# A change to a kernel

A Trainium2 kernel in Tile. Each change is traced through the code before it is run; then its result is given, and at the end why.

## The reference

~~~python
import numpy as np
import jax
import jax.numpy as jnp
def _softmax(x, axis=-1):
    return jax.nn.softmax(x, axis=axis)
def _gelu(x):
    return jax.nn.gelu(x, approximate=True)
def _silu(x):
    return jax.nn.silu(x)
def _sigmoid(x):
    return jax.nn.sigmoid(x)
def _layernorm(x, axis=-1, eps=1e-05):
    m = jnp.mean(x, axis=axis, keepdims=True)
    v = jnp.var(x, axis=axis, keepdims=True)
    return (x - m) / jnp.sqrt(v + eps)
def _scatter_add(tgt, idx, src, axis=0):
    return tgt.at[idx].add(src)
def _segment_sum(src, seg, n):
    return jax.ops.segment_sum(src, seg, n)
kernel_name = 'mk_adaln_d1_jaxref_r8_7e6d00'
def setup_inputs(seed: int=0):
    np.random.seed(seed)
    _w = jnp.asarray
    def _L0_attn_setup():
        import jax, jax.numpy as jnp
        import numpy as np
        B, S, D = (8, 256, 128)
        EPS = 1e-07
        def _loc_weights(steps):
            idx = jnp.arange(steps)
            location = jnp.abs(idx[None, :] - idx[:, None]).astype(jnp.float32)
            lw = 1.0 / (location + EPS) * (location != 0).astype(jnp.float32)
            return lw
        key = jax.random.key(seed)
        kx, kw = jax.random.split(key)
        x = jax.random.normal(kx, (B, S, D), dtype=jnp.float32)
        limit = float(np.sqrt(6.0 / (D + D)))
        W = jax.random.uniform(kw, (D, D), dtype=jnp.float32, minval=-limit, maxval=limit)
        b = jnp.zeros((D,), dtype=jnp.float32)
        return {'x': x, 'W': W, 'b': b}
    _L0_attn_in = _L0_attn_setup()
    def _L0_ffn_setup():
        import jax, jax.numpy as jnp
        import numpy as np
        D_MODEL, D_FF, N_EXPERTS, TOP_K = (128, 512, 8, 2)
        BATCH, SEQ = (2, 256)
        key = jax.random.key(seed)
        ks = jax.random.split(key, 10)
        s = 0.02
        return {'x': jax.random.normal(ks[0], (BATCH, SEQ, D_MODEL), jnp.float32), 'Wg': jax.random.normal(ks[1], (D_MODEL, N_EXPERTS), jnp.float32) * s, 'W1': jax.random.normal(ks[2], (N_EXPERTS, D_MODEL, D_FF), jnp.float32) * s, 'b1': jnp.zeros((N_EXPERTS, D_FF), jnp.float32), 'W2': jax.random.normal(ks[3], (N_EXPERTS, D_FF, D_MODEL), jnp.float32) * s, 'b2': jnp.zeros((N_EXPERTS, D_MODEL), jnp.float32), 'Ws1': jax.random.normal(ks[4], (D_MODEL, D_FF), jnp.float32) * s, 'bs1': jnp.zeros((D_FF,), jnp.float32), 'Ws2': jax.random.normal(ks[5], (D_FF, D_MODEL), jnp.float32) * s, 'bs2': jnp.zeros((D_MODEL,), jnp.float32)}
    _L0_ffn_in = _L0_ffn_setup()
    _L0_c = _w((lambda *s: np.random.randn(*s).astype(np.float32) * 0.05)(8, 128))
    _L0_wmod = _w((lambda *s: np.random.randn(*s).astype(np.float32) * 0.05)(128, 6 * 128) * 128 ** (-0.5))
    _d = {'L0_attn_x': _L0_attn_in['x'], 'L0_attn_W': _L0_attn_in['W'], 'L0_attn_b': _L0_attn_in['b'], 'L0_ffn_Wg': _L0_ffn_in['Wg'], 'L0_ffn_W1': _L0_ffn_in['W1'], 'L0_ffn_b1': _L0_ffn_in['b1'], 'L0_ffn_W2': _L0_ffn_in['W2'], 'L0_ffn_b2': _L0_ffn_in['b2'], 'L0_ffn_Ws1': _L0_ffn_in['Ws1'], 'L0_ffn_bs1': _L0_ffn_in['bs1'], 'L0_ffn_Ws2': _L0_ffn_in['Ws2'], 'L0_ffn_bs2': _L0_ffn_in['bs2'], 'L0_c': _L0_c, 'L0_wmod': _L0_wmod}
    _x0 = _d['L0_attn_x']
    _d['L0_attn_x'] = jax.random.normal(jax.random.fold_in(jax.random.key(seed), 1), (8, 1024, 128), dtype=_x0.dtype)
    del _x0
    return _d
def reference(L0_attn_x, L0_attn_W, L0_attn_b, L0_ffn_Wg, L0_ffn_W1, L0_ffn_b1, L0_ffn_W2, L0_ffn_b2, L0_ffn_Ws1, L0_ffn_bs1, L0_ffn_Ws2, L0_ffn_bs2, L0_c, L0_wmod):
    def _L0_attn_ref(x, W, b):
        import jax, jax.numpy as jnp
        import numpy as np
        B, S, D = (8, 256, 128)
        EPS = 1e-07
        def _loc_weights(steps):
            idx = jnp.arange(steps)
            location = jnp.abs(idx[None, :] - idx[:, None]).astype(jnp.float32)
            lw = 1.0 / (location + EPS) * (location != 0).astype(jnp.float32)
            return lw
        steps = x.shape[1]
        x_tran = jnp.matmul(x, W) + b
        weights = jnp.einsum('bsd,btd->bst', x_tran, x)
        lw = _loc_weights(steps)
        weights = jnp.exp(jnp.tanh(weights * lw))
        off_diag = 1.0 - jnp.eye(steps, dtype=weights.dtype)
        weights = weights * off_diag
        weights = weights / (jnp.sum(weights, axis=-1, keepdims=True) + EPS)
        return jnp.matmul(weights, x)
    def _L0_ffn_ref(x, Wg, W1, b1, W2, b2, Ws1, bs1, Ws2, bs2):
        import jax, jax.numpy as jnp
        import numpy as np
        D_MODEL, D_FF, N_EXPERTS, TOP_K = (128, 512, 8, 2)
        BATCH, SEQ = (2, 256)
        B, S, D = x.shape
        xf = x.reshape(B * S, D)
        T = B * S
        logits = xf @ Wg
        top_vals, top_idx = jax.lax.top_k(logits, TOP_K)
        top_w = jax.nn.softmax(top_vals, axis=-1)
        combine = jnp.zeros((T, N_EXPERTS), x.dtype).at[jnp.arange(T)[:, None], top_idx].add(top_w)
        h = jax.nn.relu(jnp.einsum('td,edf->tef', xf, W1) + b1)
        sparse = jnp.einsum('te,tef,efd->td', combine, h, W2)
        sparse = sparse + combine @ b2
        shared = jax.nn.relu(xf @ Ws1 + bs1) @ Ws2 + bs2
        out = sparse + shared
        return out.reshape(B, S, D)
    x = L0_attn_x
    mod = (_silu(L0_c) @ L0_wmod).reshape(L0_c.shape[0], 6, 1, -1)
    sa, ca, ga, sb, cb, gb = (mod[:, 0], mod[:, 1], mod[:, 2], mod[:, 3], mod[:, 4], mod[:, 5])
    ga = (2 * (ga >= 0) - 1) * jnp.maximum(jnp.abs(ga), 0.25)
    gb = (2 * (gb >= 0) - 1) * jnp.maximum(jnp.abs(gb), 0.25)
    h = _layernorm(x, axis=-1) * (1 + ca) + sa
    x = x + ga * _L0_attn_ref(h, L0_attn_W, L0_attn_b)
    h = _layernorm(x, axis=-1) * (1 + cb) + sb
    x = x + gb * _L0_ffn_ref(h, L0_ffn_Wg, L0_ffn_W1, L0_ffn_b1, L0_ffn_W2, L0_ffn_b2, L0_ffn_Ws1, L0_ffn_bs1, L0_ffn_Ws2, L0_ffn_bs2)
    return x
_drawn_inputs = setup_inputs
def setup_inputs(seed=0):
    import zlib
    import numpy as np
    out = dict(_drawn_inputs(seed))
    spreads = {'L0_attn_b': (0.0, 0.8),
     'L0_ffn_b1': (0.0, 0.8),
     'L0_ffn_b2': (0.0, 0.462),
     'L0_ffn_bs1': (0.0, 0.8),
     'L0_ffn_bs2': (0.0, 0.336)}
    factors = {'L0_attn_W': 8.0,
     'L0_ffn_Wg': 2.872,
     'L0_ffn_W1': 5.207,
     'L0_ffn_W2': 4.073,
     'L0_ffn_Ws1': 3.706,
     'L0_ffn_Ws2': 2.849}
    for name, (base, spread) in spreads.items():
        noise = np.random.default_rng([zlib.crc32(name.encode()), seed]).standard_normal(out[name].shape)
        drawn = base * np.exp(spread * noise) if base else spread * noise
        out[name] = jnp.asarray(drawn.astype(out[name].dtype))
    for name, factor in factors.items():
        out[name] = (out[name] * factor).astype(out[name].dtype)
    return out
~~~

## The kernel

This version passes the check below.

~~~python
from contextlib import ExitStack
import concourse.bass as bass
import concourse.tile as tile
from concourse import mybir
from concourse.masks import make_identity
from concourse._compat import with_exitstack
F32 = mybir.dt.float32
F32R = mybir.dt.float32r
BF16 = mybir.dt.bfloat16
I32 = mybir.dt.int32
AF = mybir.ActivationFunctionType
ALU = mybir.AluOpType
AX = mybir.AxisListType
PSUM = bass.MemoryType.PSUM
DRAM = bass.MemoryType.DRAM
LN_EPS = 1e-5
ATT_EPS = 1e-7
FLOOR = 0.25
LOWEST = -3.0e38
MAGIC = 0x5F3759DF
NOWHERE = 1 << 20
@with_exitstack
def kernel_body(
    ctx: ExitStack,
    tc: tile.TileContext,
    x: bass.AP,
    W: bass.AP,
    b_attn: bass.AP,
    Wg: bass.AP,
    W1: bass.AP,
    b1: bass.AP,
    W2: bass.AP,
    b2: bass.AP,
    Ws1: bass.AP,
    bs1: bass.AP,
    Ws2: bass.AP,
    bs2: bass.AP,
    c: bass.AP,
    wmod: bass.AP,
    out: bass.AP,
):
    nc = tc.nc
    B, S, D = x.shape
    E, _, DFF = W1.shape
    P = 128
    K = 2
    assert D == P
    NB = S // P
    H = 512
    NH = S // H
    HB = H // P
    FC = DFF // P
    G = 256
    GB = G // P
    NTOK = B * S
    CAP = NTOK + G
    NT = (NTOK * K + E * (G - 1)) // G
    R = D + 2
    NROW = E * CAP + G
    O_B1, O_W2 = 2 * DFF, 2 * DFF + FC
    O_B2 = O_W2 + FC * D
    WR = O_B2 + D
    PE, POOL = mybir.EngineType.PE, mybir.EngineType.Pool
    const = ctx.enter_context(tc.tile_pool(name="const", bufs=1))
    p1 = ctx.enter_context(tc.tile_pool(name="p1", bufs=1))
    p2 = ctx.enter_context(tc.tile_pool(name="p2", bufs=2))
    p3 = ctx.enter_context(tc.tile_pool(name="p3", bufs=3))
    p4 = ctx.enter_context(tc.tile_pool(name="p4", bufs=4))
    p8 = ctx.enter_context(tc.tile_pool(name="p8", bufs=8))
    small = ctx.enter_context(tc.tile_pool(name="small", bufs=2))
    dram = ctx.enter_context(tc.tile_pool(name="dram", bufs=1, space=DRAM))
    ps_mm = ctx.enter_context(tc.tile_pool(name="ps_mm", bufs=3, space=PSUM))
    ps_av = ctx.enter_context(tc.tile_pool(name="ps_av", bufs=3, space=PSUM))
    ps_tp = ctx.enter_context(tc.tile_pool(name="ps_tp", bufs=2, space=PSUM))
    def bank_mm(name: str):
        return ps_mm.tile([P, H], F32, tag="mm", name=name)
    def bank_av(name: str):
        return ps_av.tile([P, H], F32, tag="av", name=name)
    def bank_tp(name: str):
        return ps_tp.tile([P, H], F32, tag="tp", name=name)
    rows_d = dram.tile([NROW, R], F32, name="rows_d")
    res_d = dram.tile([NTOK * K, D], F32, name="res_d")
    wblk_d = dram.tile([E * P, WR], F32, name="wblk_d")
    mod_d = dram.tile([B, 6 * D], F32, name="mod_d")
    wblk_v = wblk_d.rearrange("(e p) c -> e p c", p=P)
    NV = E * FC + FC + 1 + B
    R_BS1, R_BA, R_C = E * FC, E * FC + FC, E * FC + FC + 1
    vrows = const.tile([NV, P], F32, name="vrows")
    nc.scalar.dma_start(vrows[R_C:NV, :], c)
    nc.scalar.dma_start(vrows[0:R_BS1, :], b1.rearrange("e (f p) -> (e f) p", p=P))
    nc.scalar.dma_start(vrows[R_BS1:R_BA, :], bs1.rearrange("(f p) -> f p", p=P))
    nc.scalar.dma_start(vrows[R_BA:R_C, :], b_attn.rearrange("(o p) -> o p", o=1))
    x1s = [const.tile([P, NB, D], F32, name=f"x1_{b}") for b in range(B)]
    def load_x(b: int):
        nc.sync.dma_start(x1s[b], x[b].rearrange("(n p) d -> p n d", p=P))
    load_x(0)
    wmod_sb = p4.tile([P, 6 * D], F32, tag="wt", name="wmod_sb")
    nc.sync.dma_start(wmod_sb, wmod)
    W_sb = p4.tile([P, D], F32, tag="sh", name="W_sb")
    nc.scalar.dma_start(W_sb, W)
    ident = const.tile([P, P], F32, name="ident")
    make_identity(nc, ident)
    offdiag = const.tile([P, P], F32, name="offdiag")
    nc.gpsimd.memset(offdiag, 1.0)
    nc.gpsimd.affine_select(
        out=offdiag,
        in_=offdiag,
        compare_op=ALU.not_equal,
        fill=0.0,
        base=0,
        pattern=[[-1, P]],
        channel_multiplier=1,
    )
    LOFF = S - P
    LN = LOFF + S
    lw = const.tile([P, LN], F32, name="lw")
    off_i = p3.tile([P, LN], I32, tag="big", name="off_i")
    nc.gpsimd.iota(off_i, pattern=[[1, LN]], base=-LOFF, channel_multiplier=-1)
    off = p3.tile([P, LN], F32, tag="big", name="off")
    nc.vector.tensor_copy(off, off_i)
    nc.vector.scalar_tensor_tensor(off, off, -1.0, off, op0=ALU.mult, op1=ALU.max)
    nc.vector.tensor_scalar_add(lw, off, ATT_EPS)
    nc.vector.reciprocal(lw, lw)
    nc.vector.scalar_tensor_tensor(lw, off, 0.0, lw, op0=ALU.not_equal, op1=ALU.mult)
    pcol = bank_tp("pcol")
    nc.tensor.transpose(pcol[:, :NV], vrows, ident[:NV, :NV])
    cols = const.tile([P, NV], F32, name="cols")
    nc.vector.tensor_copy(cols, pcol[:, :NV])
    siluT = const.tile([P, B], F32, name="siluT")
    nc.scalar.activation(siluT, cols[:, R_C:NV], AF.Exp, scale=-1.0)
    nc.vector.tensor_scalar_add(siluT, siluT, 1.0)
    nc.vector.reciprocal(siluT, siluT)
    nc.vector.tensor_mul(siluT, siluT, cols[:, R_C:NV])
    def floored(g, sgn):
        nc.vector.tensor_scalar(sgn, g, 0.0, 2.0, op0=ALU.is_ge, op1=ALU.mult)
        nc.vector.tensor_scalar_add(sgn, sgn, -1.0)
        nc.vector.scalar_tensor_tensor(g, g, -1.0, g, op0=ALU.mult, op1=ALU.max)
        nc.vector.scalar_tensor_tensor(g, g, FLOOR, sgn, op0=ALU.max, op1=ALU.mult)
    mrow = p3.tile([B, 6, D], F32, tag="hid", name="mrow")
    for j in range(2):
        pm = bank_tp(f"pm_{j}")
        nc.tensor.matmul(
            pm[:B, : 3 * D],
            siluT,
            wmod_sb[:, 3 * j * D : 3 * (j + 1) * D],
            start=True,
            stop=True,
        )
        nc.vector.tensor_copy(
            mrow[:, 3 * j : 3 * (j + 1), :].rearrange("b j d -> b (j d)"),
            pm[:B, : 3 * D],
        )
    msgn = p4.tile([B, D], F32, tag="sh", name="msgn")
    for j in (1, 4):
        nc.vector.tensor_scalar_add(mrow[:, j, :], mrow[:, j, :], 1.0)
    for j in (2, 5):
        floored(mrow[:, j, :], msgn)
    nc.sync.dma_start(mod_d, mrow.rearrange("b j d -> b (j d)"))
    mods = {}
    def load_mod(b: int):
        t = p2.tile([P, 5, D], F32, tag="mod", name=f"mod_{b}")
        nc.sync.dma_start(
            t.rearrange("p j d -> p (j d)"), mod_d[b, 0 : 5 * D].partition_broadcast(P)
        )
        mods[b] = t
    load_mod(0)
    gb = const.tile([P, B, D], F32, name="gb")
    nc.sync.dma_start(gb, mod_d[:, 5 * D : 6 * D].partition_broadcast(P))
    def split(hi, lo, src):
        nc.scalar.copy(hi, src)
        nc.vector.tensor_sub(lo, src, hi.bitcast(F32))
    W_hi = const.tile([P, D], F32R, name="W_hi")
    W_lo = const.tile([P, D], F32R, name="W_lo")
    split(W_hi, W_lo, W_sb)
    def normalize(dst, src, kind: str, name: str):
        st = small.tile([P, NB, nc.vector.BN_STATS_DIM], F32, tag=f"st{kind}", name=f"st_{name}")
        mv = small.tile([P, NB, nc.vector.BN_AGGR_DIM], F32, tag=f"mv{kind}", name=f"mv_{name}")
        for i in range(NB):
            nc.vector.bn_stats(st[:, i, :], src[:, i, :])
            nc.vector.bn_aggr(mv[:, i, :], st[:, i, :])
        v = small.tile([P, NB], F32, tag=f"v{kind}", name=f"v_{name}")
        nc.vector.tensor_scalar_add(v, mv[:, :, 1], LN_EPS)
        y = small.tile([P, NB], F32, tag=f"y{kind}", name=f"y_{name}")
        a = small.tile([P, NB], F32, tag=f"a{kind}", name=f"a_{name}")
        yi, vi = y.bitcast(I32), v.bitcast(I32)
        nc.vector.tensor_scalar(yi, vi, 1, None, op0=ALU.arith_shift_right)
        nc.vector.tensor_scalar(yi, yi, -1, MAGIC, op0=ALU.mult, op1=ALU.add)
        for _ in range(3):
            nc.vector.tensor_mul(a, y, y)
            nc.vector.scalar_tensor_tensor(a, a, -0.5, v, op0=ALU.mult, op1=ALU.mult)
            nc.vector.scalar_tensor_tensor(y, a, 1.5, y, op0=ALU.add, op1=ALU.mult)
        nc.vector.scalar_tensor_tensor(
            a, mv[:, :, 0], -1.0, y, op0=ALU.mult, op1=ALU.mult
        )
        for i in range(NB):
            nc.scalar.activation(
                dst[:, i, :],
                src[:, i, :],
                AF.Identity,
                bias=a[:, i : i + 1],
                scale=y[:, i : i + 1],
            )
    def transposed(hi, lo, src, name: str):
        n = hi.shape[-1] // P
        for g in range(0, n, HB):
            m = min(HB, n - g)
            pt = bank_tp(f"pt_{name}_{g}")
            for i in range(m):
                nc.tensor.transpose(pt[:, i * P : (i + 1) * P], src(g + i), ident)
            part = slice(g * P, (g + m) * P)
            split(hi[:, part], lo[:, part], pt[:, : m * P])
    def product3(acc, a_hi, a_lo, b_hi, b_lo):
        nc.tensor.matmul(acc, a_hi, b_hi, start=True, stop=False)
        nc.tensor.matmul(acc, a_hi, b_lo, start=False, stop=False)
        nc.tensor.matmul(acc, a_lo, b_hi, start=False, stop=True)
    hs, hTs, qTs, pavs, wts, openers = {}, {}, {}, {}, {}, {}
    QB = 3
    def norm1(b: int):
        mod = mods[b]
        h = p2.tile([P, NB, D + 1], F32, tag="h", name=f"h_{b}")
        hd = h[:, :, 0:D]
        nc.gpsimd.memset(h[:, :, D : D + 1], 1.0)
        normalize(hd, x1s[b], "a", f"a{b}")
        nc.gpsimd.tensor_mul(hd, hd, mod[:, 1:2, :].to_broadcast([P, NB, D]))
        nc.gpsimd.tensor_add(hd, hd, mod[:, 0:1, :].to_broadcast([P, NB, D]))
        hs[b] = h
    def turn_h(b: int):
        h = hs[b]
        hT = p1.tile([P, 2, S], F32R, tag="hT", name=f"hT_{b}")
        transposed(hT[:, 0, :], hT[:, 1, :], lambda i: h[:, i, 0:D], f"h{b}")
        hTs[b] = hT
    def queries(b: int):
        hT = hTs[b]
        qT = p1.tile([P, 2, S], F32R, tag="qT", name=f"qT_{b}")
        for g in range(NH):
            q = slice(g * H, (g + 1) * H)
            pq = bank_mm(f"pq_{b}_{g}")
            product3(pq, W_hi, W_lo, hT[:, 0, q], hT[:, 1, q])
            ba = cols[:, R_BA : R_BA + 1]
            nc.scalar.activation(qT[:, 0, q], pq, AF.Identity, bias=ba)
            nc.vector.scalar_tensor_tensor(
                qT[:, 1, q],
                pq,
                ba,
                qT[:, 0, q].bitcast(F32),
                op0=ALU.add,
                op1=ALU.subtract,
            )
        qTs[b] = qT
    def scores(b: int, n: int):
        hT, qT = hTs[b], qTs[b]
        wt = p4.tile([P, S], F32, tag="wt", name=f"wt_{b}_{n}")
        keys = slice(n * P, (n + 1) * P)
        for g in range(NH):
            q = slice(g * H, (g + 1) * H)
            psc = bank_mm(f"psc_{b}_{n}_{g}")
            product3(psc, hT[:, 0, keys], hT[:, 1, keys], qT[:, 0, q], qT[:, 1, q])
            l0 = g * H - n * P + LOFF
            nc.vector.tensor_mul(wt[:, q], psc, lw[:, l0 : l0 + H])
        nc.scalar.activation(wt, wt, AF.Tanh)
        nc.scalar.activation(wt, wt, AF.Exp)
        nc.vector.tensor_mul(wt[:, keys], wt[:, keys], offdiag)
        wts[b, n] = wt
    def attend(b: int, n: int):
        h, wt = hs[b], wts.pop((b, n))
        if n == 0:
            pavs[b] = [bank_av(f"pav_{b}_{i}") for i in range(0, NB, QB)]
        for i in range(NB):
            o = (i % QB) * (D + 1)
            opens = n == 0 and i % QB == 0
            with ExitStack() as after:
                if n == 0 and not opens:
                    after.enter_context(tc.issue_after(openers[b, i // QB]))
                mm = nc.tensor.matmul(
                    pavs[b][i // QB][:, o : o + D + 1],
                    wt[:, i * P : (i + 1) * P],
                    h[:, n, :],
                    start=opens,
                    stop=(n == NB - 1 and i in (QB - 1, 2 * QB - 1, NB - 1)),
                )
            if opens:
                openers[b, i // QB] = mm.ins
    def attended(b: int):
        mod, x1 = mods[b], x1s[b]
        for j, pa in enumerate(pavs.pop(b)):
            m = min(QB, NB - j * QB)
            pv = pa[:, : m * (D + 1)].rearrange("p (i d) -> p i d", d=D + 1)
            den = small.tile([P, QB], F32, tag="den", name=f"den_{b}_{j}")
            nc.vector.tensor_scalar_add(den[:, :m], pv[:, :, D], ATT_EPS)
            nc.vector.reciprocal(den[:, :m], den[:, :m])
            av = p4.tile([P, QB, D], F32, tag="sh", name=f"av_{b}_{j}")
            for i in range(m):
                nc.vector.scalar_tensor_tensor(
                    av[:, i, :],
                    pv[:, i, 0:D],
                    den[:, i : i + 1],
                    mod[:, 2, :],
                    op0=ALU.mult,
                    op1=ALU.mult,
                )
            xp = x1[:, j * QB : j * QB + m, :]
            nc.vector.tensor_add(xp, xp, av[:, :m, :])
    Wgx = const.tile([P, 2, E], F32R, name="Wgx")
    ws1 = const.tile([P, 2, DFF], F32R, name="ws1")
    ws2 = const.tile([P, FC, D], F32, name="ws2")
    rank = const.tile([P, NB, E], F32, name="rank")
    ecap = const.tile([P, NB, E], F32, name="ecap")
    before = const.tile([P, P], BF16, name="before")
    ones = const.tile([P, P], BF16, name="ones")
    cum = const.tile([P, 2, NB + 1, E], BF16, name="cum")
    bs2x = const.tile([2, G], F32R, name="bs2x")
    ones2 = const.tile([2, P], F32R, name="ones2")
    pad = const.tile([P, GB, R], F32, name="pad")
    first = const.tile([P, E], F32, name="first")
    wrow = const.tile([P, E], F32, name="wrow")
    upto = const.tile([P, E, E], F32, name="upto")
    t_f = const.tile([P, 1], F32, name="t_f")
    def row_group(ins):
        tc.add_to_no_dep_group("rows", ins)
    def row_writer(ins):
        tc.declare_no_dep(ins, group="rows", reason="each writes rows of its own")
        row_group(ins)
    def iota_f32(dst, pattern, base, mult, name: str):
        t = p4.tile(list(dst.shape), I32, tag="sh", name=name)
        nc.gpsimd.iota(t, pattern=pattern, base=base, channel_multiplier=mult)
        nc.vector.tensor_copy(dst, t)
    def routing_constants():
        Wg_sb = p4.tile([P, E], F32, tag="sh", name="Wg_sb")
        nc.sync.dma_start(Wg_sb, Wg)
        split(Wgx[:, 0, :], Wgx[:, 1, :], Wg_sb)
        iota_f32(rank, [[0, NB], [-1, E]], E, 0, "rank_i")
        iota_f32(ecap, [[0, NB], [CAP, E]], 0, 0, "ecap_i")
        iota_f32(first, [[CAP, E]], -E * CAP, G, "first_i")
        iota_f32(wrow, [[P, E]], 0, 0, "wrow_i")
        iota_f32(t_f, [[0, 1]], 0, 1, "t_i")
        nc.gpsimd.memset(upto, 1.0)
        nc.gpsimd.affine_select(
            out=upto,
            in_=upto,
            compare_op=ALU.is_ge,
            fill=0.0,
            base=0,
            pattern=[[1, E], [-1, E]],
            channel_multiplier=0,
        )
        nc.gpsimd.memset(ones, 1.0)
        nc.gpsimd.affine_select(
            out=before,
            in_=ones,
            compare_op=ALU.is_gt,
            fill=0.0,
            base=0,
            pattern=[[1, P]],
            channel_multiplier=-1,
        )
        nc.gpsimd.memset(cum, 0.0)
        nc.gpsimd.memset(pad, 0.0)
        nc.gpsimd.memset(pad.bitcast(I32)[:, :, D : D + 1], NOWHERE)
        w = nc.sync.dma_start(
            rows_d[E * CAP : NROW, :].rearrange("(p n) d -> p n d", n=GB), pad
        )
        row_writer(w.ins)
    def mixture_constants():
        w1f = p4.tile([P, DFF], F32, tag="sh", name="ws1_f")
        nc.sync.dma_start(w1f, Ws1)
        split(ws1[:, 0, :], ws1[:, 1, :], w1f)
        nc.sync.dma_start(ws2, Ws2.rearrange("(f p) d -> p f d", p=P))
        nc.gpsimd.memset(ones2.bitcast(F32), 1.0)
        bf = p4.tile([1, G], F32, tag="sh", name="bs2_f")
        for i in range(GB):
            nc.sync.dma_start(
                bf[:, i * D : (i + 1) * D], bs2.rearrange("(o d) -> o d", o=1)
            )
        blo = p4.tile([1, G], F32R, tag="sh", name="bs2_lo")
        split(bs2x[0:1, :], blo, bf)
        nc.sync.dma_start(bs2x[1:2, :].bitcast(F32), blo.bitcast(F32))
        nc.sync.dma_start(
            wblk_v[:, :, O_B1:O_W2].rearrange("e p f -> p e f"),
            cols[:, 0:R_BS1].rearrange("p (e f) -> p e f", f=FC),
        )
        for e in range(E):
            nc.sync.dma_start(
                wblk_v[e, :, O_W2:O_B2].rearrange("p (f d) -> p f d", d=D),
                W2[e].rearrange("(f p) d -> p f d", p=P),
            )
            nc.sync.dma_start(wblk_v[e, :, O_B2:WR], b2[e].partition_broadcast(P))
            f = p4.tile([P, DFF], F32, tag="sh", name=f"w1f_{e}")
            nc.sync.dma_start(f, W1[e])
            s = p3.tile([P, 2, DFF], F32R, tag="hid", name=f"w1s_{e}")
            split(s[:, 0, :], s[:, 1, :], f)
            nc.sync.dma_start(
                wblk_v[e, :, 0:O_B1], s.rearrange("p j f -> p (j f)").bitcast(F32)
            )
    def first_of_largest(v, name: str):
        m = small.tile([P, NB], F32, tag=f"m{name[0]}", name=f"m_{name}")
        nc.vector.tensor_reduce(m, v, AX.X, ALU.max)
        oh = small.tile([P, NB, E], F32, tag=f"oh{name[0]}", name=f"oh_{name}")
        nc.vector.tensor_tensor(
            oh, v, m.unsqueeze(2).to_broadcast([P, NB, E]), ALU.is_equal
        )
        nc.vector.tensor_mul(oh, oh, rank)
        r = small.tile([P, NB], F32, tag="r", name=f"r_{name}")
        nc.vector.tensor_reduce(r, oh, AX.X, ALU.max)
        nc.vector.tensor_tensor(
            oh, oh, r.unsqueeze(2).to_broadcast([P, NB, E]), ALU.is_equal
        )
        return m, oh
    h2Ts, sts, lgTs, picks, plis = {}, {}, {}, {}, {}
    def norm2(b: int):
        mod = mods[b]
        st = p1.tile([P, NB, K, R], F32, tag="stage", name=f"stage_{b}")
        hd = st[:, :, 0, 0:D]
        normalize(hd, x1s[b], "f", f"f{b}")
        nc.vector.tensor_mul(hd, hd, mod[:, 4:5, :].to_broadcast([P, NB, D]))
        nc.vector.tensor_add(hd, hd, mod[:, 3:4, :].to_broadcast([P, NB, D]))
        nc.scalar.copy(st[:, :, 1, 0:D], hd)
        nc.gpsimd.iota(
            st.bitcast(I32)[:, :, :, D],
            pattern=[[K * P, NB], [1, K]],
            base=b * S * K,
            channel_multiplier=K,
        )
        sts[b] = st
    def turn_m(b: int):
        st = sts[b]
        h2T = p3.tile([P, 2, S], F32R, tag="big", name=f"h2T_{b}")
        transposed(h2T[:, 0, :], h2T[:, 1, :], lambda i: st[:, i, 0, 0:D], f"m{b}")
        h2Ts[b] = h2T
    def logits(b: int):
        h2T = h2Ts[b]
        lgTs[b] = []
        for g in range(NH):
            q = slice(g * H, (g + 1) * H)
            pgT = bank_tp(f"pgT_{b}_{g}")[: 2 * E, :]
            for j in range(2):
                nc.tensor.matmul(
                    pgT,
                    Wgx.rearrange("p j e -> p (j e)"),
                    h2T[:, j, q],
                    start=(j == 0),
                    stop=(j == 1),
                )
            lg = p4.tile([2 * E, H], F32, tag="sh", name=f"lgT_{b}_{g}")
            nc.scalar.copy(lg, pgT)
            lgTs[b].append(lg)
    def pick(b: int):
        lgT = lgTs.pop(b)
        plg = bank_tp(f"plg_{b}")[:, : NB * 2 * E].rearrange("p (n e) -> p n e", e=2 * E)
        for i in range(NB):
            nc.tensor.transpose(
                plg[:, i, :],
                lgT[i // HB][:, (i % HB) * P : (i % HB + 1) * P],
                ident[: 2 * E, : 2 * E],
            )
        lg = small.tile([P, NB, E], F32, tag="lg", name=f"lg_{b}")
        nc.scalar.copy(lg, plg[:, :, E : 2 * E])
        nc.vector.tensor_add(lg, plg[:, :, 0:E], lg)
        m1, oh1 = first_of_largest(lg, f"1_{b}")
        nc.vector.scalar_tensor_tensor(lg, oh1, LOWEST, lg, op0=ALU.mult, op1=ALU.add)
        m2, oh2 = first_of_largest(lg, f"2_{b}")
        ohs = small.tile([P, NB, E], BF16, tag="ohs", name=f"ohs_{b}")
        nc.vector.tensor_add(ohs, oh1, oh2)
        cm, nx = cum[:, b % 2], cum[:, (b + 1) % 2]
        for i in range(NB):
            nc.vector.tensor_add(cm[:, i + 1, :], cm[:, i, :], ohs[:, i, :])
        nc.vector.tensor_copy(nx[:, 0, :], cm[:, NB, :])
        st = sts[b]
        w1, w2 = st[:, :, 0, D + 1], st[:, :, 1, D + 1]
        nc.vector.tensor_sub(m2, m2, m1)
        nc.scalar.activation(m2, m2, AF.Exp)
        nc.vector.tensor_scalar_add(m1, m2, 1.0)
        nc.vector.reciprocal(w1, m1)
        nc.vector.tensor_mul(w2, m2, w1)
        picks[b] = oh1, oh2, ohs
    def place(b: int):
        oh1, oh2, ohs = picks.pop(b)
        cm = cum[:, b % 2]
        ppl = bank_tp(f"ppl_{b}")[:, : NB * E]
        nc.tensor.matmul(
            ppl, before, ohs.rearrange("p n e -> p (n e)"), start=True, stop=False
        )
        nc.tensor.matmul(
            ppl, ones, cm[:, 0:NB, :].rearrange("p n e -> p (n e)"), start=False, stop=True
        )
        pl = small.tile([P, NB, E], F32, tag="pl", name=f"pl_{b}")
        nc.vector.tensor_add(pl, ppl.rearrange("p (n e) -> p n e", e=E), ecap)
        plf = small.tile([P, NB, K], F32, tag="plf", name=f"plf_{b}")
        pk = small.tile([P, NB, E], F32, tag="pk", name=f"pk_{b}")
        for k, oh in enumerate((oh1, oh2)):
            nc.vector.tensor_mul(pk, pl, oh)
            nc.vector.tensor_reduce(plf[:, :, k], pk, AX.X, ALU.add)
        pli = small.tile([P, NB, K], I32, tag="pli", name=f"pli_{b}")
        nc.vector.tensor_copy(pli, plf)
        plis[b] = pli
    def scatter(b: int, blocks):
        st, pli = sts[b], plis[b]
        for i in blocks:
            for k in range(K):
                s = nc.gpsimd.indirect_dma_start(
                    out=rows_d,
                    out_offset=bass.IndirectOffsetOnAxis(ap=pli[:, i, k : k + 1], axis=0),
                    in_=st[:, i, k, :],
                    in_offset=None,
                    bounds_check=NROW - 1,
                    oob_is_err=False,
                )
                row_writer(s.ins)
    def full_tiles(b: int):
        return max(0, -((E * (G - 1) - K * S * (b + 1)) // G))
    tabs, started = {}, {}
    tile_stage = []
    def table(b: int, n: int):
        last = b == B - 1
        assert n <= P
        pn = bank_tp(f"pn_{b}")[:, :E]
        nc.tensor.matmul(pn, ones, cum[:, (b + 1) % 2, 0, :], start=True, stop=True)
        def vec(tag: str, dt=F32, w: int = E):
            return small.tile([P, w], dt, tag=f"t_{tag}", name=f"t_{tag}_{b}")
        cnt = vec("cnt")
        nc.vector.tensor_copy(cnt, pn)
        if last:
            ends = vec("ends", I32)
            nc.vector.tensor_add(ends, cnt, ecap[:, 0, :])
            for e in range(E):
                r = nc.sync.value_load(
                    ends[0:1, e : e + 1], min_val=e * CAP, max_val=e * CAP + NTOK
                )
                w = nc.sync.dma_start(
                    rows_d[bass.ds(r, G), :].rearrange("(p n) d -> p n d", n=GB), pad
                )
                row_writer(w.ins)
        ni = vec("ni", I32)
        nc.vector.tensor_scalar_add(ni, cnt, float(G - 1 if last else 0))
        nc.vector.tensor_scalar(
            ni, ni, G.bit_length() - 1, None, op0=ALU.arith_shift_right
        )
        left = vec("left")
        nc.vector.tensor_copy(left, ni)
        done = started.get("done")
        if done is not None:
            nc.vector.tensor_sub(left, left, done)
        ee = small.tile([P, E, E], F32, tag="t_ee", name=f"t_ee_{b}")
        nc.vector.tensor_mul(ee, upto, left.unsqueeze(1).to_broadcast([P, E, E]))
        end = vec("end")
        nc.vector.tensor_reduce(end, ee, AX.X, ALU.add)
        beg = vec("beg")
        nc.vector.tensor_sub(beg, end, left)
        here, past = vec("here"), vec("past")
        nc.vector.tensor_scalar(here, beg, t_f, None, op0=ALU.is_le)
        nc.vector.tensor_scalar(past, end, t_f, None, op0=ALU.is_le)
        nc.vector.tensor_sub(here, here, past)
        row = vec("row")
        if done is None:
            nc.vector.tensor_scalar_mul(row, beg, -1.0)
        else:
            nc.vector.tensor_sub(row, done, beg)
        nc.vector.scalar_tensor_tensor(
            row, row, float(G), first, op0=ALU.mult, op1=ALU.add
        )
        nc.vector.tensor_mul(row, row, here)
        sel = vec("sel", F32, 2)
        nc.vector.tensor_reduce(sel[:, 0:1], row, AX.X, ALU.add)
        nc.vector.tensor_scalar_add(sel[:, 0:1], sel[:, 0:1], float(E * CAP))
        nc.vector.tensor_mul(here, here, wrow)
        nc.vector.tensor_reduce(sel[:, 1:2], here, AX.X, ALU.add)
        tt = vec("tt", I32, 2)
        nc.vector.tensor_copy(tt, sel)
        if not last:
            new = vec("new")
            nc.vector.tensor_scalar(new, beg, -1.0, float(n), op0=ALU.mult, op1=ALU.add)
            nc.vector.scalar_tensor_tensor(
                new, new, 0.0, left, op0=ALU.max, op1=ALU.min
            )
            if done is not None:
                nc.vector.tensor_add(new, new, done)
            started["done"] = new
        for i in range(n):
            tabs[len(tile_stage)] = tt, i
            tile_stage.append(b)
    xrs, wbs, rhTs, hids = {}, {}, {}, {}
    XR = [(p8, "xr")] * 8
    WB = [(p3, "wb")] * 3
    XR_END = XR + [(p2, "h")] * 2
    WB_END = WB + [(p1, "hT"), (p1, "qT"), (p1, "stage")]
    def fetch_rows(t: int):
        tt, i = tabs[t]
        r = nc.sync.value_load(tt[i : i + 1, 0:1], min_val=0, max_val=E * CAP)
        bufs = XR_END if tile_stage[t] == B - 1 else XR
        pool, tag = bufs[t % len(bufs)]
        xr = pool.tile([P, GB, R], F32, tag=tag, name=f"xr_{t}")
        w = nc.sync.dma_start(
            xr, rows_d[bass.ds(r, G), :].rearrange("(p n) d -> p n d", n=GB)
        )
        row_group(w.ins)
        xrs[t] = xr
    def fetch_weights(t: int):
        tt, i = tabs[t]
        r = nc.sync.value_load(tt[i : i + 1, 1:2], min_val=0, max_val=(E - 1) * P)
        bufs = WB_END if tile_stage[t] == B - 1 else WB
        pool, tag = bufs[t % len(bufs)]
        wb = pool.tile([P, WR], F32R, tag=tag, name=f"wb_{t}")
        nc.sync.dma_start(wb.bitcast(F32), wblk_d[bass.ds(r, P), :])
        wbs[t] = wb
    def turn(t: int):
        hT = p4.tile([P, 2, G], F32R, tag="rhT", name=f"rhT_{t}")
        xr = xrs[t]
        transposed(hT[:, 0, :], hT[:, 1, :], lambda i: xr[:, i, 0:D], f"r{t}")
        rhTs[t] = hT
    def up(name: str, w, hT_hi, hT_lo, bias):
        hid = p3.tile([P, FC, G], F32, tag="hid", name=f"hid_{name}")
        for f in range(0, FC, 2):
            pu = bank_mm(f"pu_{name}_{f}").rearrange("p (k g) -> p k g", k=2)
            for k in range(2):
                fs = slice((f + k) * P, (f + k + 1) * P)
                product3(pu[:, k, :], w[:, 0, fs], w[:, 1, fs], hT_hi, hT_lo)
            for k in range(2):
                nc.scalar.activation(
                    hid[:, f + k, :], pu[:, k, :], AF.Relu, bias=bias(f + k)
                )
        return hid
    def down(acc, hid, w, opened: bool):
        for i in range(GB):
            o = slice(i * P, (i + 1) * P)
            for f in range(FC):
                nc.tensor.matmul(
                    acc[:, o],
                    hid[:, f, o],
                    w[:, f, :],
                    start=(f == 0 and not opened),
                    stop=(f == FC - 1 and (i == GB - 1 or not opened)),
                )
    def up_routed(t: int):
        hT, wb = rhTs.pop(t), wbs[t]
        hids[t] = up(
            f"r{t}",
            wb[:, 0:O_B1].rearrange("p (j f) -> p j f", j=2),
            hT[:, 0, :],
            hT[:, 1, :],
            lambda f: wb.bitcast(F32)[:, O_B1 + f : O_B1 + f + 1],
        )
    def down_routed(t: int):
        xr, hid, wf = xrs.pop(t), hids.pop(t), wbs.pop(t).bitcast(F32)
        pd = bank_tp(f"pd_r{t}")[:, :G]
        down(pd, hid, wf[:, O_W2:O_B2].rearrange("p (f d) -> p f d", d=D), False)
        y = p3.tile([P, GB, D], F32, tag="ry", name=f"ry_{t}")
        nc.vector.tensor_add(
            y,
            pd.rearrange("p (i d) -> p i d", d=D),
            wf[:, O_B2:WR].unsqueeze(1).to_broadcast([P, GB, D]),
        )
        nc.vector.tensor_mul(
            y, y, xr[:, :, D + 1 : D + 2].to_broadcast([P, GB, D])
        )
        for i in range(GB):
            s = nc.gpsimd.indirect_dma_start(
                out=res_d,
                out_offset=bass.IndirectOffsetOnAxis(
                    ap=xr.bitcast(I32)[:, i, D : D + 1], axis=0
                ),
                in_=y[:, i, :],
                in_offset=None,
                bounds_check=NTOK * K - 1,
                oob_is_err=False,
            )
            tc.declare_no_dep(s.ins, group="res", reason="each writes rows of its own")
            tc.add_to_no_dep_group("res", s.ins)
    def up_shared(b: int, r: int):
        h2T = h2Ts[b]
        q = slice(r * G, (r + 1) * G)
        hids[b, r] = up(
            f"s{b}_{r}",
            ws1,
            h2T[:, 0, q],
            h2T[:, 1, q],
            lambda f: cols[:, R_BS1 + f : R_BS1 + f + 1],
        )
    def down_shared(b: int, r: int):
        pd = bank_tp(f"pd_s{b}_{r}")[:, :G]
        nc.tensor.matmul(pd, ones2, bs2x, start=True, stop=False)
        down(pd, hids.pop((b, r)), ws2, True)
        t = p3.tile([P, GB, D], F32, tag="ry", name=f"sh_{b}_{r}")
        nc.vector.tensor_mul(
            t,
            pd.rearrange("p (i d) -> p i d", d=D),
            gb[:, b : b + 1, :].to_broadcast([P, GB, D]),
        )
        xp = x1s[b][:, r * GB : (r + 1) * GB, :]
        nc.gpsimd.tensor_add(xp, xp, t)
    units = []
    at = {"unit": 0, "rows": 0, "weights": 0, "turn": 0, "down": 0}
    def share(b: int):
        units.extend((b, r) for r in range(S // G))
    def tiles(n: int):
        k = sum(1 for u in units if isinstance(u, int))
        units.extend(range(k, k + n))
    def ahead(what: str, upto: int, do, ready):
        while at[what] < min(upto, len(units)):
            u = units[at[what]]
            if isinstance(u, int):
                if not ready(u):
                    break
                do(u)
            at[what] += 1
    def fetch():
        i = at["unit"]
        ahead("rows", i + 5, fetch_rows, lambda t: t in tabs)
        ahead("weights", i + 4, fetch_weights, lambda t: t in tabs)
    def fill(n: int):
        for _ in range(n):
            i = at["unit"]
            fetch()
            ahead("turn", i + 3, turn, lambda t: t in xrs)
            if i < len(units):
                u = units[i]
                up_routed(u) if isinstance(u, int) else up_shared(*u)
                at["unit"] += 1
            if at["down"] < i:
                u = units[at["down"]]
                down_routed(u) if isinstance(u, int) else down_shared(*u)
                at["down"] += 1
    def combine(b: int):
        x1 = x1s[b]
        y = p3.tile([P, NB, K, D], F32, tag="big", name=f"res_{b}")
        src = res_d[b * S * K : (b + 1) * S * K, :]
        nc.sync.dma_start(
            y.rearrange("p n k d -> p n (k d)"),
            src.rearrange("(n p k) d -> p n (k d)", p=P, k=K),
        )
        u = y[:, :, 0, :]
        nc.gpsimd.tensor_add(u, u, y[:, :, 1, :])
        nc.vector.tensor_mul(u, u, gb[:, b : b + 1, :].to_broadcast([P, NB, D]))
        nc.vector.tensor_add(u, u, x1)
        nc.sync.dma_start(out[b].rearrange("(n p) d -> p n d", p=P), u)
    with tc.manual_schedule(engines={PE, POOL}):
        norm1(0)
        turn_h(0)
        queries(0)
        routing_constants()
        mixture_constants()
        sent = 0
        for b in range(B):
            if b + 1 < B:
                load_x(b + 1)
                load_mod(b + 1)
            if b >= 2:
                share(b - 2) if b < B - 1 else None
            steps = {}
            if b:
                late = 2 if b <= 2 else 0
                steps = {
                    0: [norm2],
                    2 + late: [turn_m],
                    3 + late: [logits],
                    4 + late: [pick],
                    5 + late: [place],
                }
            rate = 0 if b < 2 else (0.5 if b == 2 else 1.3)
            owed = 0.0
            for n in range(NB + 2):
                if n < NB:
                    scores(b, n)
                if n == NB and b + 1 < B:
                    turn_h(b + 1)
                if n == NB + 1 and b + 1 < B:
                    queries(b + 1)
                if n >= 2:
                    attend(b, n - 2)
                if n == 1 and b >= 3:
                    k = full_tiles(b - 2) - sent
                    table(b - 2, k)
                    tiles(k)
                    sent += k
                for f in steps.get(n, ()):
                    f(b - 1)
                if n == 3 and b + 1 < B:
                    norm1(b + 1)
                if b and n >= 7:
                    scatter(b - 1, range((n - 7) * 3, min(NB, (n - 6) * 3)))
                owed += rate
                fill(int(owed))
                owed -= int(owed)
            attended(b)
        b = B - 1
        norm2(b)
        k = full_tiles(b - 1) - sent
        table(b - 1, k)
        tiles(k)
        sent += k
        fill(4)
        turn_m(b)
        fill(1)
        logits(b)
        fill(1)
        pick(b)
        fill(2)
        place(b)
        scatter(b, range(NB))
        fill(len(units) - at["unit"])
        table(b, NT - sent)
        tiles(NT - sent)
        for b in range(B - 3, B):
            share(b)
        fill(len(units) + 1 - at["unit"])
        for b in range(B):
            combine(b)
_INS = [
    "L0_attn_x",
    "L0_attn_W",
    "L0_attn_b",
    "L0_ffn_Wg",
    "L0_ffn_W1",
    "L0_ffn_b1",
    "L0_ffn_W2",
    "L0_ffn_b2",
    "L0_ffn_Ws1",
    "L0_ffn_bs1",
    "L0_ffn_Ws2",
    "L0_ffn_bs2",
    "L0_c",
    "L0_wmod",
]
_OUTS = [((8, 1024, 128), "float32")]
def kernel(**inputs):
    import numpy as _np
    import concourse.bacc as _bacc
    import concourse.tile as _tile
    from concourse import mybir as _mybir
    from concourse.bass_utils import run_bass_kernel_spmd as _run
    nc = _bacc.Bacc("TRN2", target_bir_lowering=False, num_devices=1)
    arrays, args = {}, []
    for name in _INS:
        a = _np.ascontiguousarray(inputs[name])
        arrays[f"in_{name}_dram"] = a
        args.append(nc.dram_tensor(f"in_{name}_dram", a.shape, _mybir.dt.from_np(a.dtype), kind="ExternalInput").ap())
    for i, (shape, dtype) in enumerate(_OUTS):
        dt = _mybir.dt.from_np(_np.dtype(dtype))
        args.append(nc.dram_tensor(f"out_{i}_dram", shape, dt, kind="ExternalOutput").ap())
    with _tile.TileContext(nc) as tc:
        kernel_body(tc, *args)
    r = _run(nc, [arrays], core_ids=[0])
    got = tuple(r.results[0][f"out_{i}_dram"] for i in range(len(_OUTS)))
    return got[0]
~~~

## The check

Each version is built for the chip and then run in the instruction-level simulator with its race detector on. The run must end, and the outputs must be finite and agree with the reference within bounds. A version can fail by a data race, a semaphore race, a deadlock, NaN or inf, wrong values, a read of memory that it has not written, or a refusal by the build. The simulator fills memory that was never written with NaN and refuses most reads of bytes that still belong to an earlier tile. Tile gives a tile its slot at its first write; tiles of one tag take their slots in the order in which the code first writes them, while other ready work may be reordered; a deadlock over slots is found when the kernel is built.

## Change 1, to the kernel above

~~~diff
--- before.py
+++ after.py
@@ -82,6 +82,8 @@
     res_d = dram.tile([NTOK * K, D], F32, name="res_d")
     wblk_d = dram.tile([E * P, WR], F32, name="wblk_d")
     mod_d = dram.tile([B, 6 * D], F32, name="mod_d")
+    lw1_d = dram.tile([2 * S], F32, name="lw1_d")
+    lwx_d = dram.tile([P * 2 * S], F32, name="lwx_d")
     wblk_v = wblk_d.rearrange("(e p) c -> e p c", p=P)
     NV = E * FC + FC + 1 + B
     R_BS1, R_BA, R_C = E * FC, E * FC + FC, E * FC + FC + 1
@@ -113,15 +115,26 @@
     )
     LOFF = S - P
     LN = LOFF + S
-    lw = const.tile([P, LN], F32, name="lw")
-    off_i = p3.tile([P, LN], I32, tag="big", name="off_i")
-    nc.gpsimd.iota(off_i, pattern=[[1, LN]], base=-LOFF, channel_multiplier=-1)
-    off = p3.tile([P, LN], F32, tag="big", name="off")
+    LW = 2 * S
+    LC = LW // P
+    off_i = p4.tile([P, LC], I32, tag="sh", name="off_i")
+    nc.gpsimd.iota(off_i, pattern=[[1, LC]], base=-S, channel_multiplier=LC)
+    off = p4.tile([P, LC], F32, tag="sh", name="off")
+    lw1 = p4.tile([P, LC], F32, tag="sh", name="lw1")
     nc.vector.tensor_copy(off, off_i)
     nc.vector.scalar_tensor_tensor(off, off, -1.0, off, op0=ALU.mult, op1=ALU.max)
-    nc.vector.tensor_scalar_add(lw, off, ATT_EPS)
-    nc.vector.reciprocal(lw, lw)
-    nc.vector.scalar_tensor_tensor(lw, off, 0.0, lw, op0=ALU.not_equal, op1=ALU.mult)
+    nc.vector.tensor_scalar_add(lw1, off, ATT_EPS)
+    nc.vector.reciprocal(lw1, lw1)
+    nc.vector.scalar_tensor_tensor(lw1, off, 0.0, lw1, op0=ALU.not_equal, op1=ALU.mult)
+    nc.scalar.dma_start(lw1_d.rearrange("(p c) -> p c", c=LC), lw1)
+    nc.scalar.dma_start(
+        lwx_d.rearrange("(p w) -> p w", w=LW), lw1_d.partition_broadcast(P)
+    )
+    lw = const.tile([P, LN], F32, name="lw")
+    nc.scalar.dma_start(
+        lw,
+        lwx_d[P : P + P * (LW - 1)].rearrange("(p w) -> p w", w=LW - 1)[:, 0:LN],
+    )
     pcol = bank_tp("pcol")
     nc.tensor.transpose(pcol[:, :NV], vrows, ident[:NV, :NV])
     cols = const.tile([P, NV], F32, name="cols")
@@ -136,6 +149,13 @@
         nc.vector.tensor_scalar_add(sgn, sgn, -1.0)
         nc.vector.scalar_tensor_tensor(g, g, -1.0, g, op0=ALU.mult, op1=ALU.max)
         nc.vector.scalar_tensor_tensor(g, g, FLOOR, sgn, op0=ALU.max, op1=ALU.mult)
+    sbc = p4.tile([P, P], F32, tag="sh", name="sbc")
+    nc.vector.tensor_copy(sbc, siluT[:, 0:1].to_broadcast([P, P]))
+    pm0 = bank_tp("pm0")[:, : 2 * D]
+    nc.tensor.matmul(pm0, sbc, wmod_sb[:, 0 : 2 * D], start=True, stop=True)
+    mod0 = p4.tile([P, 2, D], F32, tag="sh", name="mod0")
+    nc.vector.tensor_copy(mod0[:, 0, :], pm0[:, 0:D])
+    nc.vector.tensor_scalar_add(mod0[:, 1, :], pm0[:, D : 2 * D], 1.0)
     mrow = p3.tile([B, 6, D], F32, tag="hid", name="mrow")
     for j in range(2):
         pm = bank_tp(f"pm_{j}")
@@ -216,13 +236,14 @@
     hs, hTs, qTs, pavs, wts, openers = {}, {}, {}, {}, {}, {}
     QB = 3
     def norm1(b: int):
-        mod = mods[b]
+        mod = mods[b] if b else mod0
+        eng = nc.gpsimd if b else nc.vector
         h = p2.tile([P, NB, D + 1], F32, tag="h", name=f"h_{b}")
         hd = h[:, :, 0:D]
         nc.gpsimd.memset(h[:, :, D : D + 1], 1.0)
         normalize(hd, x1s[b], "a", f"a{b}")
-        nc.gpsimd.tensor_mul(hd, hd, mod[:, 1:2, :].to_broadcast([P, NB, D]))
-        nc.gpsimd.tensor_add(hd, hd, mod[:, 0:1, :].to_broadcast([P, NB, D]))
+        eng.tensor_mul(hd, hd, mod[:, 1:2, :].to_broadcast([P, NB, D]))
+        eng.tensor_add(hd, hd, mod[:, 0:1, :].to_broadcast([P, NB, D]))
         hs[b] = h
     def turn_h(b: int):
         h = hs[b]
@@ -408,7 +429,7 @@
     h2Ts, sts, lgTs, picks, plis = {}, {}, {}, {}, {}
     def norm2(b: int):
         mod = mods[b]
-        st = p1.tile([P, NB, K, R], F32, tag="stage", name=f"stage_{b}")
+        st = p2.tile([P, NB, K, R], F32, tag="stage", name=f"stage_{b}")
         hd = st[:, :, 0, 0:D]
         normalize(hd, x1s[b], "f", f"f{b}")
         nc.vector.tensor_mul(hd, hd, mod[:, 4:5, :].to_broadcast([P, NB, D]))
@@ -581,7 +602,7 @@
     XR = [(p8, "xr")] * 8
     WB = [(p3, "wb")] * 3
     XR_END = XR + [(p2, "h")] * 2
-    WB_END = WB + [(p1, "hT"), (p1, "qT"), (p1, "stage")]
+    WB_END = WB + [(p1, "hT"), (p1, "qT"), (p2, "stage"), (p2, "stage")]
     def fetch_rows(t: int):
         tt, i = tabs[t]
         r = nc.sync.value_load(tt[i : i + 1, 0:1], min_val=0, max_val=E * CAP)
@@ -731,6 +752,8 @@
         nc.vector.tensor_mul(u, u, gb[:, b : b + 1, :].to_broadcast([P, NB, D]))
         nc.vector.tensor_add(u, u, x1)
         nc.sync.dma_start(out[b].rearrange("(n p) d -> p n d", p=P), u)
+    quota = {1: 2, 2: 4, 3: 8, 4: 10, 5: 10, 6: 10, 7: 8}
+    held = {3: 6, 4: 6, 5: 6, 6: 7, 7: 7}
     with tc.manual_schedule(engines={PE, POOL}):
         norm1(0)
         turn_h(0)
@@ -742,20 +765,16 @@
             if b + 1 < B:
                 load_x(b + 1)
                 load_mod(b + 1)
-            if b >= 2:
-                share(b - 2) if b < B - 1 else None
-            steps = {}
-            if b:
-                late = 2 if b <= 2 else 0
-                steps = {
-                    0: [norm2],
-                    2 + late: [turn_m],
-                    3 + late: [logits],
-                    4 + late: [pick],
-                    5 + late: [place],
-                }
-            rate = 0 if b < 2 else (0.5 if b == 2 else 1.3)
-            owed = 0.0
+            steps = {4: turn_m, 5: logits, 6: pick, 7: place} if b else {}
+            if b == 1:
+                share(0)
+                share(1)
+            elif 3 <= b < B - 1:
+                tiles(held[b])
+                share(b - 1)
+            elif b == B - 1:
+                tiles(held[b])
+            lo = 8 if b == 1 else 0
             for n in range(NB + 2):
                 if n < NB:
                     scores(b, n)
@@ -765,28 +784,33 @@
                     queries(b + 1)
                 if n >= 2:
                     attend(b, n - 2)
+                if n == 0 and b:
+                    norm2(b - 1)
                 if n == 1 and b >= 3:
                     k = full_tiles(b - 2) - sent
                     table(b - 2, k)
-                    tiles(k)
                     sent += k
-                for f in steps.get(n, ()):
-                    f(b - 1)
+                if n in steps:
+                    steps[n](b - 1)
                 if n == 3 and b + 1 < B:
                     norm1(b + 1)
-                if b and n >= 7:
-                    scatter(b - 1, range((n - 7) * 3, min(NB, (n - 6) * 3)))
-                owed += rate
-                fill(int(owed))
-                owed -= int(owed)
+                if b and n >= 8:
+                    scatter(b - 1, range((n - 8) * 3, (n - 7) * 3))
+                if b > 1 and n == 0:
+                    scatter(b - 2, range(6, NB))
+                if b and n >= lo:
+                    m = NB + 2 - lo
+                    k = quota[b] * (n - lo + 1) // m - quota[b] * (n - lo) // m
+                    fill(k)
             attended(b)
         b = B - 1
         norm2(b)
+        scatter(b - 1, range(6, NB))
         k = full_tiles(b - 1) - sent
         table(b - 1, k)
-        tiles(k)
         sent += k
-        fill(4)
+        tiles(sent - sum(1 for u in units if isinstance(u, int)))
+        fill(5)
         turn_m(b)
         fill(1)
         logits(b)
~~~

### Trace

1. The hunks in order:
 - DRAM tiles `lw1_d` (2048 floats) and `lwx_d` (262144 floats).
 - `lw` built through those tiles; `off_i`, `off`, `lw1` use tag "sh".
 - `sbc`, `pm0`, `mod0`: a modulation of batch 0 by a broadcast matmul.
 - `norm1`: batch 0 uses `mod0` and the vector engine.
 - `stage` moves from p1 to p2; `WB_END` lists it twice.
 - `quota` and `held` tables.
 - The batch loop: new `steps`, `share`, `tiles`, `scatter` and `fill` placement.
 - The tail: remaining scatter, `tiles(sent - ...)`, `fill(5)`.

2. Does the new `lw` hold the same numbers? S=1024, LW=2048, LC=16. Flat element j of `lw1_d` holds the weight of |j-1024|. `lwx_d` repeats it 128 times. The read takes flat index 128 + p*2047 + w, which is row p, column 128-p+w. For p=127, w=0 the column is 1; for p=0, w=1919 it is 2047, so no row is crossed. The distance is 128-p+w-1024 = w-p-896, the old iota with base -896. The slice ends at 128+128*2047 = 262144, the exact size. The three DMAs go through tracked tiles, so each waits for the one before; the Trainium skill's DMA page demands that wait on completion, and the semaphores come from the framework. Values and order hold.

3. Is `mod0` right? `sbc` is [128,128] with every column silu(c) of batch 0; the product with `wmod_sb[:, 0:256]` puts sa and ca on every partition. `mod0[:, 0]` is sa, `mod0[:, 1]` is 1+ca, matching what `norm1` indexes. `pm0` is 256 fp32 in one bank. The vector copies read one PSUM operand each. `attended(0)` and `norm2(0)` still use `mods[0]`.

4. Tag "sh" has four slots. `W_sb`, `off_i`, `off`, `lw1` fill them; `sbc` takes the one freed by the copy of `off_i`, and `mod0` and `msgn` the next freed. `W_sb` is read by a split that needs none of the later tiles. No cycle there.

5. Space, per partition. const: 57792. p1: hT and qT, 16384. p2: h 8256, mod 5120, stage 16640, total 30016. p3: big 24576, hid 12288, wb 20064, ry 3072, total 60000. p4: 16384+8192+8192 = 32768. p8: 8448. small: about 6016. The sum is 211424 against 208 KiB = 212992. It fits, by about 1.5 KiB; the skill's SBUF page gives 208 KiB only as an approximate figure, so a small risk stays.

6. Stage lifetime. At b, n=0, `norm2(b-1)` writes a stage while stage b-2 still owes blocks 6 and 7; stage b-3 finished at n=0 of the previous batch. Two slots suffice. Blocks: n=8 gives 0..2, n=9 gives 3..5, the next n=0 gives 6 and 7, and after the loop `scatter(b - 1, range(6, NB))` covers batch 6. All rows precede `table(b-2)` at n=1. `pli` has two slots and `place(b-1)` is only at n=7, so the late blocks still read their own indices.

7. Are tiles ready when a unit needs them? `full_tiles(b)` is 1+8b: 9, 17, 25, 33, 41, and 49 at the tail. `held` adds 6, 6, 6, 7, 7, so 32 tiles by b=7, always within the tables. Units: 0-7 are share(0), share(1); at b=3 tiles 0-5 take 8-13 and share(2) takes 14-17; at b=4 tiles 6-11 take 18-23 and share(3) 24-27; at b=5 tiles 12-17 take 28-33 and share(4) 34-37; at b=6 tiles 18-24 take 38-44 and share(5) 45-48; at b=7 tiles 25-31 take 49-55.

8. Progress of `at["unit"]` at the batch ends: 2, 6, 14, 24, 34, 44, 52. First trips: b=1 runs units 0 and 1 at n=8 and 9, after `turn_m(0)` at n=4. b=2 runs 2, 3, 4, 5 at n=2, 4, 7, 9; unit 4 needs `h2Ts[1]`, made at n=4. Middle: b=3 runs nothing at n=0, and at n=1 fills unit 6 after `table(1, 9)`. b=4 at n=0 fetches unit 18, tile 6, inside the first nine. Last: b=7 starts at unit 44, tile 24, and the shared units of batch 5 follow. No KeyError or missing table arises.

9. Does anything run twice or not at all? Inside the loop, `share(0)` and `share(1)` come at b=1, and `share(b - 1)` for b=3..6 gives batches 2, 3, 4, 5. Previously `share(b - 2)` for b=2..6 gave 0..4. The tail lines `for b in range(B - 3, B): share(b)` are in no hunk and still give 5, 6, 7. So batch 5 is shared twice: units 45-48 and four more at the end.

10. Is the second pass harmless? `down_shared(5, r)` computes gb times the shared FFN and does `nc.gpsimd.tensor_add(xp, xp, t)` into `x1s[5]`. `hids[5, r]` is made afresh by `up_shared`, and `h2Ts[5]` is never dropped, so it computes the same term again. `x1s[5]` receives it twice, and `combine(5)` adds `x1s[5]` into the output. No guard skips a repeated unit. |gb| is at least 0.25 and the shared weights are scaled up, so the extra term is of ordinary size over a whole batch.

11. Could this stop earlier? Tag "big" has three slots; h2T_5, h2T_6 and h2T_7 are live at the tail, as three. `turn_m(7)` takes the slot of h2T_4, last read by unit 37 at b=6. `combine` follows every share. Repeated tile names such as `hid_s5_0` occur; nothing printed shows a refusal.

12. `WB_END` has seven entries for seven slots; the stage slots are freed by scatters traced before the last table. Weight fetches wait only for earlier downs, whose own inputs were fetched first.

13. Ranking: the double addition for batch 5 is certain on every schedule. The tight space and the repeated names are only possible build refusals. The forecast is finite, wrong output in batch 5.

Verdict before the run: it gives wrong values (chance of passing: 3 in 100).

### Result

The version gave wrong values.

~~~text
output 0 (8, 1024, 128): relative error 8.945e-02 (under 2e-2 is asked for); farthest at (5, 614, 47): -2.36037540435791 for -1.0615487098693848
~~~

## Trying a fix

Steps 9 and 10 found this fault. The farthest element, (5, 614, 47), lies in batch 5, which both `share(b - 1)` at b=6 and the tail's `range(B - 3, B)` enqueue; the relative error is 8.945e-02. The tail must name batches 6 and 7 only.

~~~diff
--- before.py
+++ after.py
@@ -823,5 +823,5 @@
         table(b, NT - sent)
         tiles(NT - sent)
-        for b in range(B - 3, B):
+        for b in range(B - 2, B):
             share(b)
         fill(len(units) + 1 - at["unit"])
~~~

The loop shares batches 0 to 5 once each and the tail shares 6 and 7, so 32 shared units remain beside the 71 tiles. The patch adds no tile and only removes four units after the last routed tile, so the space total and the earlier slot order stay as they ran. A smaller error hidden behind batch 5 is the remaining risk; it looks slight, since every other count of the trace agrees. Chance of passing: 95 in 100.

The patched version passed the check.

The run confirms that the double share was the whole failure under this check; the patched version was not run on a chip. The patch cures the fault, adds no ordering and keeps every hunk, giving up only the repeated units. "The tail must name batches 6 and 7 only" is too strong: the tail could keep batch 5 if the loop's `share(b - 1)` at b=6 were dropped instead.

## Why change 1 failed

The rule comes from the code: a unit that accumulates into `x1s` must be queued once per batch, since nothing skips a repeat. Before the change the loop shared `b - 2` for b = 2 to 6, batches 0 to 4, and stopped exactly where the tail begins. A chip would execute the same instructions and add the term twice as well (not run).

The trace in hindsight. The forecast before the first run was right. Step 9 decided it by listing the `share` calls of loop and tail, and step 10 followed the second pass; both hold. The result settles that the build took the space and the repeated names left open in steps 5 and 11. The repeated names go with the second pass, and the patched version no longer produces them; the tight space remains there and passes. Step 11 rested in part on unprinted builder behaviour, without bearing on the verdict. The "only" in step 12 is false: the first weight tile in the `hT` or `qT` slot waits for the readers of `hT_7` or `qT_7`, which are no downs. Those readers are traced before the last table, so no deadlock follows.

To carry over. When a change shifts which batch a loop iteration queues, list every batch queued by the loop and by the unchanged tail together, and check that each accumulating unit appears exactly once.
